# A change to a kernel

A Trainium2 kernel in raw Bass. Each change is traced through the code before it is run; then its result is given, and at the end why.

## The inputs

The reference program's inputs, by name, type and shape:

~~~text
L0_attn_x: float32 [1, 2048, 128]
L0_attn_Wk: float32 [128, 128]
L0_attn_Wv: float32 [128, 128]
L0_attn_Wr: float32 [128, 128]
L0_attn_Wo: float32 [128, 128]
L0_attn_time_decay: float32 [128]
L0_attn_time_first: float32 [128]
L0_attn_mix_k: float32 [1, 1, 128]
L0_attn_mix_v: float32 [1, 1, 128]
L0_attn_mix_r: float32 [1, 1, 128]
L0_ffn_router_w: float32 [128, 8]
L0_ffn_w1: float32 [8, 128, 512]
L0_ffn_b1: float32 [8, 512]
L0_ffn_w2: float32 [8, 128, 512]
L0_ffn_b2: float32 [8, 512]
L0_ffn_w3: float32 [8, 512, 128]
L0_ffn_b3: float32 [8, 128]
~~~

## The kernel

This version passes the check below. Parts that the changes do not touch are left out, as marked.

~~~python
import concourse.bass as bass
from concourse import mybir
from contextlib import ExitStack
def rwkv_time_mix_then_routed_moe(
    nc: bass.Bass,
    x_d: bass.AP,
    wkT_d: bass.AP,
    wvT_d: bass.AP,
    wrT_d: bass.AP,
    woT_d: bass.AP,
    cols_d: bass.AP,
    router_d: bass.AP,
    wexp_d: bass.AP,
    b1_d: bass.AP,
    b2_d: bass.AP,
    b3_d: bass.AP,
    out_d: bass.AP,
):
    f32, f32r, i32 = mybir.dt.float32, mybir.dt.float32r, mybir.dt.int32
    ALU = mybir.AluOpType
    ACT = mybir.ActivationFunctionType
    AXX = mybir.AxisListType.X
    P = 128
    T, C = x_d.shape
    E = router_d.shape[1]
    F = b1_d.shape[1]
    K = 2
    NT = T // P
    CT = 4
    CW = CT * P
    NC = T // CW
    NF = F // P
    WE = 3 * F
    NS = K * T // P + E - 1
    NSP = NS + NS % 2
    KN = K * NT
    EPS = 1e-5
    NEG = -1e38
    NB3 = E * C // P
    SKIP = 2 * K * T
    xn2_d = nc.dram_tensor("xn2_rows", (T, C), f32, kind="Internal").ap()
    z_d = nc.dram_tensor("expert_rows", (K * T, C), f32, kind="Internal").ap()
    bias_d = nc.dram_tensor("bias_rows", (3, 2, E * F), f32, kind="Internal").ap()
    with ExitStack() as ctx:
        def sb(name, shape, dt=f32):
            return ctx.enter_context(nc.sbuf_tensor(name, shape, dt))
        def sem(name):
            return ctx.enter_context(nc.semaphore(name))
        ident = sb("ident", [P, P])
        ones = sb("ones", [P, P])
        before = sb("before", [P, P])
# ... lines 52 to 62 left out
        router = sb("router", [C, E])
# ... lines 64 to 83 left out
        psum = [ctx.enter_context(nc.psum_tensor(f"bank{i}", [P, 512], f32)) for i in range(8)]
# ... lines 85 to 99 left out
        k_ready, v_ready, absr, er_ready, softplus_ready, logsig_ready = (
            sem("k_ready"), sem("v_ready"), sem("absr"), sem("er_ready"), sem("softplus_ready"), sem("logsig_ready"))
        state_pad, m_ready, a_ready, b_ready, d_ready, dmin_ready, dmax_ready = (
            sem("state_pad"), sem("m_ready"), sem("a_ready"), sem("b_ready"), sem("d_ready"),
            sem("dmin_ready"), sem("dmax_ready"))
        ea_ready, eb_ready, e1_ready, e2_ready = sem("ea_ready"), sem("eb_ready"), sem("e1_ready"), sem("e2_ready")
        pv_ready, num_ready, den_ready, n1_ready, n2_ready, n_ready, q1_ready = (
            sem("pv_ready"), sem("num_ready"), sem("den_ready"), sem("n1_ready"), sem("n2_ready"),
            sem("n_ready"), sem("q1_ready"))
        lnq_ready, scale_log, scale_ready, rwkv_ready = (
            sem("lnq_ready"), sem("scale_log"), sem("scale_ready"), sem("rwkv_ready"))
        o_psum, x2_ready = sem("o_psum"), sem("x2_ready")
        xn2_ready, xn2_out = ([sem(f"{n}{c}") for c in range(NC)] for n in ("xn2_ready", "xn2_out"))
        xn2T_psum, xn2T_ready, logits_psum = sem("xn2T_psum"), sem("xn2T_ready"), sem("logits_psum")
# ... lines 114 to 126 left out
        def sp(name, shape, dt=f32):
            return phase.enter_context(nc.sbuf_tensor(name, shape, dt))
        with ExitStack() as phase:
# ... lines 130 to 137 left out
            ea = sp("ea", [C, 2, CW])
            eb = sp("eb", [C, 2, CW])
            e1 = sp("e1", [C, 2, CW])
            e2 = sp("e2", [C, 2, CW])
            qq = sp("qq", [C, 2, CW])
            xn2 = sp("xn2", [P, 2, CT, C])
            xn2T = sp("xn2T", [C, CW])
        late = ctx.enter_context(ExitStack())
        phase = late
        bias = sp("bias", [P, E * F], f32r)
        with ExitStack() as phase:
            onehot = sp("onehot", [P, KN, P], f32r)
            hi_oh = sp("hi_oh", [P, KN, NSP])
# ... lines 151 to 181 left out
            hid = sp("hid", [P, 2, F])
            hh = sp("hh", [P, 2, F], f32r)
            hl = sp("hl", [P, 2, F], f32r)
            yrow = sp("yrow", [P, 2, C])
            zrow = sp("zrow", [P, K, NT, C])
        block = ctx.enter_context(nc.Block())
        ps_T, ps_K, ps_V, ps_O, ps_T2, ps_L = psum[0:6]
        ps_R = psum[6:8]
        pe_rows, pe_y = psum[0], psum[7]
        pe_h1, pe_h2, pe_hT = psum[1:3], psum[3:5], psum[5:7]
        def tiles(buf, c):
            return buf[:, c * CT:(c + 1) * CT]
        def ln_tiles(g):
            if g < 2:
                return slice(CT, NT) if g else slice(0, CT)
            return slice(NT + (g - 2) * CT, NT + (g - 1) * CT)
        def ln_count(g):
            return ln_tiles(g).stop
        def raw_blocks(e):
            raw = w_raw[:, e % 2]
            return (raw[:, 0:2 * F].rearrange("p (b f) -> p b f", f=F),
                    raw[:, 2 * F:].rearrange("p (b c) -> p b c", c=C))
        def split_blocks(e):
            at = e * 2 * WE
            up = w_two[:, at:at + 4 * F].rearrange("p (b h f) -> p h b f", h=2, f=F)
            down = w_two[:, at + 4 * F:at + 2 * WE].rearrange("p (b h c) -> p h b c", h=2, c=C)
            return (up[:, 0], up[:, 1]), (down[:, 0], down[:, 1])
        @block.sync
        def _(sp):
            def load_weights(e):
                if e >= 2:
                    sp.wait_ge(wlo_ready, e - 1)
                sp.dma_start(w_raw[:, e % 2], wexp_d[:, e]).then_inc(w_in[e % 2], 16)
            def load_tokens(c):
                sp.dma_start(tiles(xs, c), x_d.rearrange("(n p) c -> p n c", p=P)[:, c * CT:(c + 1) * CT])\
                  .then_inc(x_in[c], 16)
# ... lines 218 to 225 left out
            load_weights(1)
            sp.dma_start(router[:], router_d).then_inc(router_in, 16)
            sp.dma_start(b_raw[:, 0], b1_d.rearrange("e (q f) -> (e q) f", q=P // E)).then_inc(bias_in, 16)
            sp.dma_start(b_raw[:, 1], b2_d.rearrange("e (q f) -> (e q) f", q=P // E)).then_inc(bias_in, 16)
# ... lines 230 to 258 left out
            for c in range(NC):
                sp.wait_ge(out_ready, c + 1)
                sp.dma_start(out_d.rearrange("(n p) c -> p n c", p=P)[:, c * CT:(c + 1) * CT], tiles(xs, c))\
                  .then_inc(out_stored, 16)
            sp.wait_ge(out_stored, 16 * NC)
        @block.gpsimd
        def _(pool):
            g = nc.gpsimd
            g.memset(eps[:], EPS).then_inc(pool_step, 1)
            g.memset(ident[:], 0.0).then_inc(pool_step, 1)
            g.memset(ones[:], 1.0).then_inc(pool_step, 1)
            pool.wait_ge(pool_step, 3)
            g.affine_select(out=ident[:], in_=ident[:], compare_op=ALU.not_equal, fill=1.0, base=0,
                            pattern=[[-1, P]], channel_multiplier=1).then_inc(pool_step, 1)
            g.affine_select(out=before[:], in_=ones[:], compare_op=ALU.is_gt, fill=0.0, base=0,
                            pattern=[[1, P]], channel_multiplier=-1).then_inc(pool_step, 1)
            g.iota(iota_f[:], pattern=[[1, P]], base=0, channel_multiplier=0,
                   allow_small_or_imprecise_dtypes=True).then_inc(pool_step, 1)
            g.iota(pair_id[:], pattern=[[P, KN]], base=1, channel_multiplier=1,
                   allow_small_or_imprecise_dtypes=True).then_inc(pool_step, 1)
            pool.wait_ge(pool_step, 7)
            g.engine_nop().then_inc(ident_ready, 1)
            g.memset(xnT[:, 0:1], 0.0).then_inc(xnT_pad, 1)
            g.memset(mst[:, 0:1], NEG).then_inc(state_pad, 1)
            g.memset(num[:, 0:1], 0.0).then_inc(state_pad, 1)
            g.memset(den[:, 0:1], 0.0).then_inc(state_pad, 1)
            n = 7
            for i in range(3):
                g.affine_select(out=sel_tmp[:], in_=ones[:], compare_op=ALU.is_ge, fill=0.0, base=-2 * i,
                                pattern=[[0, P]], channel_multiplier=1).then_inc(pool_step, 1)
                n += 1
                pool.wait_ge(pool_step, n)
                g.affine_select(out=sel[i][:], in_=sel_tmp[:], compare_op=ALU.is_ge, fill=0.0, base=2 * i + 1,
                                pattern=[[0, P]], channel_multiplier=-1).then_inc(pool_step, 1)
                n += 1
                pool.wait_ge(pool_step, n)
            g.engine_nop().then_inc(consts_ready, 1)
            pool.wait_ge(bhi_ready, 1)
            g.tensor_tensor(b_lo[:], b_raw[:], b_hi[:].bitcast(f32), ALU.subtract).then_inc(blo_ready, 1)
            def weights_lo(e):
                pool.wait_ge(whi_ready, e + 1)
                for whole, (hi, lo) in zip(raw_blocks(e), split_blocks(e)):
                    last = g.tensor_tensor(lo, whole, hi.bitcast(f32), ALU.subtract)
                last.then_inc(wlo_ready, 1)
            def state_exponents(c):
                b, now, prev = c % 2, slice(1 + c * CW, 1 + (c + 1) * CW), slice(c * CW, (c + 1) * CW)
                pool.wait_ge(m_ready, c + 1)
                if c >= 2:
                    pool.wait_ge(den_ready, c - 1)
                    pool.wait_ge(num_ready, c - 1)
                g.tensor_tensor(ea[:, b], mst[:, prev], mst[:, now], ALU.subtract).then_inc(a_ready, 1)
                g.tensor_tensor(eb[:, b], kk[:, b], mst[:, now], ALU.subtract).then_inc(b_ready, 1)
            def state_value(c):
                b = c % 2
                pool.wait_ge(eb_ready, c + 1)
                pool.wait_ge(v_ready, c + 1)
                pool.wait_ge(d_ready, c + 1)
                g.tensor_tensor(kk[:, b], eb[:, b], vv[:, b], ALU.mult).then_inc(pv_ready, 1)
            def current_share(c):
                b = c % 2
                pool.wait_ge(e2_ready, c + 1)
                g.tensor_tensor(vv[:, b], e2[:, b], vv[:, b], ALU.mult).then_inc(n2_ready, 1)
            def add_shares(c):
                b = c % 2
                pool.wait_ge(n1_ready, c + 1)
                pool.wait_ge(n2_ready, c + 1)
                g.tensor_tensor(e1[:, b], e1[:, b], vv[:, b], ALU.add).then_inc(n_ready, 1)
            weights_lo(0)
            state_exponents(0)
            state_value(0)
            state_exponents(1)
            current_share(0)
            state_value(1)
            add_shares(0)
            current_share(1)
            add_shares(1)
            state_exponents(2)
            state_value(2)
            state_exponents(3)
            current_share(2)
            state_value(3)
            add_shares(2)
            current_share(3)
            weights_lo(1)
            add_shares(3)
            weights_lo(2)
            weights_lo(3)
            pool.wait_ge(o_psum, NC)
            g.memset(bias[:].bitcast(f32), 0.0).then_inc(bias_zero, 1)
            for e in range(4, E):
                weights_lo(e)
            def gather(j, p, waits=True):
                if waits:
                    pool.wait_ge(rowsT_psum, j - 1)
                    pool.sem_inc(pool_passed, 1)
                g.tensor_copy(gat_now[:, p:p + 1], gat_i[:, bass.ds(j, 1)]).then_inc(gat_ready, 1)
                pool.wait_ge(gat_ready, j + 1)
                pool.sem_inc(pool_passed, 1)
                g.indirect_dma_start(
                    out=rows[:, p], out_offset=None, in_=xn2_d,
                    in_offset=bass.IndirectOffsetOnAxis(ap=gat_now[:, p:p + 1], axis=0))\
                 .then_inc(rows_in[p], 16)
            def scatter(j, p):
                pool.wait_ge(y_ready, j + 1)
                pool.sem_inc(pool_passed, 1)
                g.tensor_copy(sca_now[:, p:p + 1], sca_i[:, bass.ds(j, 1)]).then_inc(sca_ready, 1)
                pool.wait_ge(sca_ready, j + 1)
                pool.sem_inc(pool_passed, 1)
                g.indirect_dma_start(
                    out=z_d, out_offset=bass.IndirectOffsetOnAxis(ap=sca_now[:, p:p + 1], axis=0),
                    in_=yrow[:, p], in_offset=None, bounds_check=K * T - 1, oob_is_err=False)\
                 .then_inc(y_out[p], 16)
            pool.wait_ge(idx_ready, 4)
            for c in range(NC):
                pool.wait_ge(xn2_out[c], 16)
            LAG = 5
            for j in range(LAG):
# ... lines 376 to 384 left out
        def _(act):
# ... lines 386 to 388 left out
            a.activation(wdec[:], cols[:, 0:1], ACT.Exp).then_inc(wdec_exp, 1)
            def inverse_root_guess(g):
                s, n = ln_tiles(g), g + 1
                act.wait_ge(aggr_ready, ln_count(g))
                act.wait_ge(ident_ready, 1)
                a.activation(lnv[:, s], mv[:, s, 1], ACT.Ln, bias=eps[:, 0:1]).then_inc(lnv_ready, 1)
                act.wait_ge(lnv_ready, n)
                a.activation(rstd0[:, s], lnv[:, s], ACT.Exp, scale=-0.5).then_inc(rstd0_ready, 1)
            def token_rows(c):
                act.wait_ge(nmr_ready, 1 + (c > 0))
                if c >= 2:
                    act.wait_ge(xnT_psum, c - 1)
                for t in range(c * CT, (c + 1) * CT):
                    last = a.activation(xn[:, c % 2, t % CT], xs[:, t], ACT.Identity, bias=nmr[:, t:t + 1],
                                        scale=rstd[:, t:t + 1])
                last.then_inc(xn_ready, 1)
            def token_columns(c):
                act.wait_ge(xnT_psum, c + 1)
                a.activation(xnT[:, 1 + c * CW:1 + (c + 1) * CW], ps_T[:], ACT.Copy).then_inc(xnT_ready, 1)
            def keys(c):
                act.wait_ge(k_psum, c + 1)
                if c >= 2:
                    act.wait_ge(num_ready, c - 1)
                a.activation(kk[:, c % 2], ps_K[:], ACT.Copy).then_inc(k_ready, 1)
            def values(c):
                act.wait_ge(v_psum, c + 1)
                if c >= 2:
                    act.wait_ge(n_ready, c - 1)
                a.activation(vv[:, c % 2], ps_V[:], ACT.Copy).then_inc(v_ready, 1)
            def receptance_magnitude(c):
                act.wait_ge(r_psum, c + 1)
                if c >= 2:
                    act.wait_ge(scale_log, c - 1)
                a.activation(rr[:, c % 2], ps_R[c % 2][:], ACT.Abs).then_inc(absr, 1)
            def receptance_exponential(c):
                act.wait_ge(absr, c + 1)
                a.activation(rr[:, c % 2], rr[:, c % 2], ACT.Exp, scale=-1.0).then_inc(er_ready, 1)
            def receptance_logarithm(c):
                act.wait_ge(er_ready, c + 1)
                a.activation(rr[:, c % 2], rr[:, c % 2], ACT.Ln, bias=1.0).then_inc(softplus_ready, 1)
            def weights_hi(e):
                act.wait_ge(w_in[e % 2], 16 * (e // 2 + 1))
                for whole, (hi, _) in zip(raw_blocks(e), split_blocks(e)):
                    last = a.activation(hi, whole, ACT.Copy)
                last.then_inc(whi_ready, 1)
            def decay_exponential(c):
                act.wait_ge(a_ready, c + 1)
                act.wait_ge(mix_ready, 2)
                a.activation(ea[:, c % 2], ea[:, c % 2], ACT.Exp, bias=wdec[:, 0:1]).then_inc(ea_ready, 1)
            def key_exponential(c):
                act.wait_ge(b_ready, c + 1)
                a.activation(eb[:, c % 2], eb[:, c % 2], ACT.Exp).then_inc(eb_ready, 1)
            def past_exponential(c):
                act.wait_ge(dmax_ready, c + 1)
                a.activation(e1[:, c % 2], e1[:, c % 2], ACT.Exp, scale=-1.0).then_inc(e1_ready, 1)
            def current_exponential(c):
                act.wait_ge(dmin_ready, c + 1)
                a.activation(e2[:, c % 2], e2[:, c % 2], ACT.Exp).then_inc(e2_ready, 1)
            def denominator_logarithm(c):
                act.wait_ge(qsum_ready, c + 1)
                a.activation(qq[:, c % 2], qq[:, c % 2], ACT.Ln).then_inc(lnq_ready, 1)
            def output_scale(c):
                act.wait_ge(scale_log, c + 1)
                a.activation(qq[:, c % 2], qq[:, c % 2], ACT.Exp).then_inc(scale_ready, 1)
            def second_rows(c):
                act.wait_ge(nmr_ready, 3 + c)
                for t in range(c * CT, (c + 1) * CT):
                    last = a.activation(xn2[:, c % 2, t % CT], xs[:, t], ACT.Identity,
                                        bias=nmr[:, NT + t:NT + t + 1], scale=rstd[:, NT + t:NT + t + 1])
                last.then_inc(xn2_ready[c], 1)
            def second_columns(c):
                act.wait_ge(xn2T_psum, c + 1)
                if c >= 1:
                    act.wait_ge(logits_psum, c)
                a.activation(xn2T[:], ps_T2[:], ACT.Copy).then_inc(xn2T_ready, 1)
            inverse_root_guess(0)
            token_rows(0)
            weights_hi(0)
            token_columns(0)
            inverse_root_guess(1)
            act.wait_ge(bias_in, 48)
            act.wait_ge(bias_pad, 1)
            a.activation(b_hi[:], b_raw[:], ACT.Copy).then_inc(bhi_ready, 1)
            keys(0)
            token_rows(1)
            values(0)
            token_rows(2)
            token_columns(1)
            decay_exponential(0)
            key_exponential(0)
            past_exponential(0)
            receptance_magnitude(0)
            keys(1)
            current_exponential(0)
            receptance_exponential(0)
            values(1)
            receptance_logarithm(0)
            decay_exponential(1)
            token_rows(3)
            key_exponential(1)
            token_columns(2)
            past_exponential(1)
            denominator_logarithm(0)
            receptance_magnitude(1)
            receptance_exponential(1)
            current_exponential(1)
            output_scale(0)
            receptance_logarithm(1)
            keys(2)
            token_columns(3)
            denominator_logarithm(1)
            values(2)
            output_scale(1)
            keys(3)
            decay_exponential(2)
            key_exponential(2)
            past_exponential(2)
            receptance_magnitude(2)
            receptance_exponential(2)
            current_exponential(2)
            decay_exponential(3)
            key_exponential(3)
            receptance_logarithm(2)
            values(3)
            current_exponential(3)
            denominator_logarithm(2)
            receptance_magnitude(3)
            past_exponential(3)
            receptance_exponential(3)
            output_scale(2)
            receptance_logarithm(3)
            denominator_logarithm(3)
            weights_hi(1)
            inverse_root_guess(2)
            second_rows(0)
            output_scale(3)
            inverse_root_guess(3)
            weights_hi(2)
            second_columns(0)
            second_rows(1)
            inverse_root_guess(4)
            second_columns(1)
            weights_hi(3)
            inverse_root_guess(5)
            second_columns(2)
            weights_hi(4)
            second_columns(3)
            weights_hi(5)
            act.wait_ge(route, 2)
            a.activation(pr[:], pr[:], ACT.Exp).then_inc(exp_ready, 1)
            for e in range(6, E):
                weights_hi(e)
            act.preload_act_table_set("silu_and_others")
            def x_hi(j, p, first=False):
                act.wait_ge(rowsT_psum, j + 1)
                if not first:
                    act.wait_ge(h2_psum, j - 1)
                a.activation(xh[:, p], pe_rows[:, 0:P], ACT.Copy).then_inc(xh_ready, 1)
            def silu_of(j, p, first=False):
                act.wait_ge(h1_psum, j + 1)
                if not first:
                    act.wait_ge(hid_ready, j - 1)
                a.activation(silu[:, p], pe_h1[p][:], ACT.Silu).then_inc(silu_ready, 1)
            def hid_hi(j, p, first=False):
                act.wait_ge(hidT_psum, j + 1)
                if not first:
                    act.wait_ge(y_psum, j - 1)
                a.activation(hh[:, p], pe_hT[p][:], ACT.Copy).then_inc(hh_ready, 1)
            x_hi(0, 0, first=True)
            x_hi(1, 1, first=True)
# ... lines 559 to 577 left out
        def _(dve):
            v = nc.vector
            def statistics(g):
                s, n = ln_tiles(g), ln_count(g)
                for t in range(s.start, s.stop):
                    v.bn_stats(stats[:, t], xs[:, t % NT]).then_inc(stats_ready, 1)
            def aggregate(g):
                s, n = ln_tiles(g), ln_count(g)
                dve.wait_ge(stats_ready, n)
                for t in range(s.start, s.stop):
                    v.bn_aggr(mv[:, t], stats[:, t]).then_inc(aggr_ready, 1)
            def newton_step(g):
                s, n = ln_tiles(g), g + 1
                dve.wait_ge(rstd0_ready, n)
                v.scalar_tensor_tensor(nwt[:, s], rstd0[:, s], -0.5, rstd0[:, s], ALU.mult, ALU.mult)\
                 .then_inc(newton, 1)
                dve.wait_ge(newton, 2 * n - 1)
                v.scalar_tensor_tensor(nwt[:, s], mv[:, s, 1], EPS, nwt[:, s], ALU.add, ALU.mult).then_inc(newton, 1)
                dve.wait_ge(newton, 2 * n)
                v.scalar_tensor_tensor(rstd[:, s], nwt[:, s], 1.5, rstd0[:, s], ALU.add, ALU.mult)\
                 .then_inc(rstd_ready, 1)
                dve.wait_ge(rstd_ready, n)
                v.scalar_tensor_tensor(nmr[:, s], mv[:, s, 0], -1.0, rstd[:, s], ALU.mult, ALU.mult)\
                 .then_inc(nmr_ready, 1)
            def prepare_decay():
                dve.wait_ge(wdec_exp, 1)
                v.tensor_scalar(wdec[:], wdec[:], -1.0, None, ALU.mult).then_inc(mix_ready, 1)
                v.memset(wdec_row[:], 0.0).then_inc(mix_ready, 1)
                dve.wait_ge(mix_ready, 2)
                v.tensor_scalar(wdec_row[:], wdec_row[:], wdec[:, 0:1], None, ALU.add).then_inc(mix_ready, 1)
            def prepare_projections():
                v.tensor_scalar(omix[:], cols[:, 2:5], -1.0, 1.0, ALU.mult, ALU.add).then_inc(mix_ready, 1)
                dve.wait_ge(mix_ready, 4)
                dve.wait_ge(proj_in, 64)
                for i in range(3):
                    v.tensor_scalar(wcur[:, i], wT[:, i], cols[:, 2 + i:3 + i], None, ALU.mult).then_inc(wscaled, 1)
                    v.tensor_scalar(wprev[:, i], wT[:, i], omix[:, i:i + 1], None, ALU.mult).then_inc(wscaled, 1)
            def span(c):
                return slice(1 + c * CW, 1 + (c + 1) * CW), slice(c * CW, (c + 1) * CW)
            def running_maximum(c):
                now, prev = span(c)
                dve.wait_ge(k_ready, c + 1)
                v.tensor_tensor_scan(mst[:, now], wdec_row[:], kk[:, c % 2], mst[:, c * CW:c * CW + 1],
                                     ALU.add, ALU.max).then_inc(m_ready, 1)
            def output_exponent(c):
                now, prev = span(c)
                dve.wait_ge(m_ready, c + 1)
                if c >= 2:
                    dve.wait_ge(o_psum, c - 1)
                v.scalar_tensor_tensor(e1[:, c % 2], kk[:, c % 2], cols[:, 1:2], mst[:, prev], ALU.add, ALU.subtract)\
                 .then_inc(d_ready, 1)
            def d_min(c):
                dve.wait_ge(d_ready, c + 1)
                if c >= 2:
                    dve.wait_ge(n2_ready, c - 1)
                v.tensor_scalar(e2[:, c % 2], e1[:, c % 2], 0.0, None, ALU.min).then_inc(dmin_ready, 1)
            def d_max(c):
                v.tensor_scalar(e1[:, c % 2], e1[:, c % 2], 0.0, None, ALU.max).then_inc(dmax_ready, 1)
            def denominator(c):
                now, prev = span(c)
                dve.wait_ge(ea_ready, c + 1)
                dve.wait_ge(eb_ready, c + 1)
                v.tensor_tensor_scan(den[:, now], ea[:, c % 2], eb[:, c % 2], den[:, c * CW:c * CW + 1],
                                     ALU.mult, ALU.add).then_inc(den_ready, 1)
            def numerator(c):
                now, prev = span(c)
                dve.wait_ge(pv_ready, c + 1)
                v.tensor_tensor_scan(num[:, now], ea[:, c % 2], kk[:, c % 2], num[:, c * CW:c * CW + 1],
                                     ALU.mult, ALU.add).then_inc(num_ready, 1)
            def past_denominator(c):
                now, prev = span(c)
                dve.wait_ge(e1_ready, c + 1)
                dve.wait_ge(den_ready, c + 1)
                v.tensor_tensor(qq[:, c % 2], e1[:, c % 2], den[:, prev], ALU.mult).then_inc(q1_ready, 1)
            def output_denominator(c):
                dve.wait_ge(q1_ready, c + 1)
                dve.wait_ge(e2_ready, c + 1)
                v.tensor_tensor(qq[:, c % 2], e2[:, c % 2], qq[:, c % 2], ALU.add).then_inc(qsum_ready, 1)
            def past_numerator(c):
                now, prev = span(c)
                dve.wait_ge(num_ready, c + 1)
                v.tensor_tensor(e1[:, c % 2], e1[:, c % 2], num[:, prev], ALU.mult).then_inc(n1_ready, 1)
            def log_sigmoid(c):
                dve.wait_ge(softplus_ready, c + 1)
                v.scalar_tensor_tensor(rr[:, c % 2], ps_R[c % 2][:], 0.0, rr[:, c % 2], ALU.min, ALU.subtract)\
                 .then_inc(logsig_ready, 1)
            def output_scale_log(c):
                dve.wait_ge(lnq_ready, c + 1)
                dve.wait_ge(logsig_ready, c + 1)
                v.tensor_tensor(qq[:, c % 2], rr[:, c % 2], qq[:, c % 2], ALU.subtract).then_inc(scale_log, 1)
            def output(c):
                dve.wait_ge(scale_ready, c + 1)
                dve.wait_ge(n_ready, c + 1)
                v.tensor_tensor(e1[:, c % 2], e1[:, c % 2], qq[:, c % 2], ALU.mult).then_inc(rwkv_ready, 1)
            def residual(c):
                dve.wait_ge(o_psum, c + 1)
                v.tensor_tensor(tiles(xs, c), ps_O[:].rearrange("p (t c) -> p t c", c=C), tiles(xs, c),
                                ALU.add).then_inc(x2_ready, 1)
            def second_statistics(c):
                dve.wait_ge(x2_ready, c + 1)
                statistics(2 + c)
            def second_rows(c):
                dve.wait_ge(nmr_ready, 3 + c)
                dve.wait_ge(xn2_out[c - 2], 16)
                dve.wait_ge(xn2T_psum, c - 1)
                for t in range(c * CT, (c + 1) * CT):
                    last = v.tensor_scalar(xn2[:, c % 2, t % CT], xs[:, t], rstd[:, NT + t:NT + t + 1],
                                           nmr[:, NT + t:NT + t + 1], ALU.mult, ALU.add)
                last.then_inc(xn2_ready[c], 1)
            dve.wait_ge(x_in[0], 16)
            statistics(0)
# ... lines 689 to 699 left out
            dve.wait_ge(state_pad, 3)
            running_maximum(0)
            output_exponent(0)
            d_min(0)
            d_max(0)
            denominator(0)
            past_denominator(0)
            running_maximum(1)
            output_exponent(1)
            d_min(1)
            output_denominator(0)
            numerator(0)
            past_numerator(0)
            d_max(1)
            log_sigmoid(0)
            denominator(1)
            past_denominator(1)
            output_scale_log(0)
            numerator(1)
            output_denominator(1)
            output(0)
            log_sigmoid(1)
            past_numerator(1)
            running_maximum(2)
            output_scale_log(1)
            output_exponent(2)
            output(1)
            d_min(2)
            residual(0)
            d_max(2)
            running_maximum(3)
            denominator(2)
            past_denominator(2)
            output_exponent(3)
            numerator(2)
            d_min(3)
            past_numerator(2)
            output_denominator(2)
            denominator(3)
            d_max(3)
            log_sigmoid(2)
            output_scale_log(2)
            past_denominator(3)
            output_denominator(3)
            numerator(3)
            log_sigmoid(3)
            second_statistics(0)
            aggregate(2)
            residual(1)
            past_numerator(3)
            output(2)
            newton_step(2)
            second_statistics(1)
            output_scale_log(3)
            aggregate(3)
            residual(2)
            output(3)
            newton_step(3)
            second_statistics(2)
            residual(3)
            aggregate(4)
            second_statistics(3)
            newton_step(4)
            second_rows(2)
            aggregate(5)
            newton_step(5)
            second_rows(3)
            n = [0]
            def step(ins):
                n[0] += 1
                ins.then_inc(route, 1)
                dve.wait_ge(route, n[0])
            def over_e(t):
                return t.unsqueeze(2).broadcast_to([P, NT, E])
            logits = ps_L[:, 0:NT * E].rearrange("p (n e) -> p n e", e=E)
            dve.wait_ge(logits_psum, NC)
            step(v.tensor_reduce(red[:], logits, AXX, ALU.max))
            step(v.tensor_tensor(pr[:], logits, over_e(red[:]), ALU.subtract))
# ... lines 778 to 793 left out
            v.tensor_tensor(mask[:], oh[0][:].rearrange("p n e -> p e n"), oh[1][:].rearrange("p n e -> p e n"),
                            ALU.add).then_inc(mask_ready, 1)
            dve.wait_ge(rank_psum, 1)
            flat = "p e n -> p (e n)"
            step(v.tensor_copy(tot[:].rearrange(flat), ps_K[:, 0:E * NT]))
            step(v.tensor_tensor_scan(incl[:].rearrange(flat), keep[:].rearrange(flat), tot[:].rearrange(flat),
                                      0.0, ALU.mult, ALU.add))
            step(v.tensor_tensor(pos[:], incl[:], tot[:], ALU.subtract))
            step(v.tensor_tensor(pos[:].rearrange(flat), ps_T2[:, 0:E * NT], pos[:].rearrange(flat), ALU.add))
            step(v.tensor_scalar(tcount[:], iota_f[:, 0:NT].unsqueeze(1).broadcast_to([P, E, NT]), float(P), None,
                                 ALU.mult))
            step(v.tensor_tensor(tcount[:], incl[:, :, NT - 1:NT].broadcast_to([P, E, NT]), tcount[:], ALU.is_gt))
            step(v.tensor_reduce(ntile[:], tcount[:], AXX, ALU.add))
            step(v.tensor_tensor_scan(tend[:], ones[:, 0:E], ntile[:], 0.0, ALU.mult, ALU.add))
            step(v.tensor_tensor(tbase[:], tend[:], ntile[:], ALU.subtract))
# ... lines 809 to 838 left out
            def x_lo(j, p):
                dve.wait_ge(xh_ready, j + 1)
                v.tensor_tensor(xl[:, p], pe_rows[:, 0:P], xh[:, p].bitcast(f32), ALU.subtract)\
                 .then_inc(xl_ready, 1)
            def hidden(j, p, first=False):
                dve.wait_ge(silu_ready, j + 1)
                dve.wait_ge(h2_psum, j + 1)
                if not first:
                    dve.wait_ge(hidT_psum, j - 1)
                v.tensor_tensor(hid[:, p], silu[:, p], pe_h2[p][:], ALU.mult).then_inc(hid_ready, 1)
            def hid_lo(j, p):
                dve.wait_ge(hh_ready, j + 1)
                v.tensor_tensor(hl[:, p], pe_hT[p][:], hh[:, p].bitcast(f32), ALU.subtract).then_inc(hl_ready, 1)
            def y_copy(j, p, scattered=None):
                dve.wait_ge(y_psum, j + 1)
                if scattered is not None:
                    dve.wait_ge(y_out[p], scattered)
                v.tensor_reduce(yrow[:, p], pe_y[:, 0:2 * C].rearrange("p (h c) -> p c h", h=2), AXX, ALU.add)\
                 .then_inc(y_ready, 1)
# ... lines 858 to 885 left out
            for c in range(NC):
                dve.wait_ge(z_in[c], 16 * K)
                for k in range(K):
                    for t in range(c * CT, (c + 1) * CT):
                        last = v.scalar_tensor_tensor(xs[:, t], zrow[:, k, t], gates[:, k, t:t + 1], xs[:, t],
                                                      ALU.mult, ALU.add)
                        last.then_inc(mixed, 1)
                    if k == 0:
                        dve.wait_ge(mixed, 2 * CT * c + CT)
# ... lines 895 to 897 left out
        def _(pe):
            m = nc.tensor
            pe.wait_ge(ident_ready, 1)
            for _ in range(16):
                m.matmul(ps_O[:, 0:P], ident[:], ident[:], start=True, stop=True)
            def rows_to_channels(c):
                pe.wait_ge(xn_ready, c + 1)
                if c:
                    pe.wait_ge(xnT_ready, c)
                for t in range(CT):
                    last = m.transpose(ps_T[:, t * P:(t + 1) * P], xn[:, c % 2, t], ident[:])
                last.then_inc(xnT_psum, 1)
            def project(c, w):
                bank, done, free, n = ((ps_K, k_psum, k_ready, c), (ps_V, v_psum, v_ready, c),
                                       (ps_R[c % 2], r_psum, logsig_ready, c - 1))[w]
                pe.wait_ge(xnT_ready, c + 1)
                if n >= 1:
                    pe.wait_ge(free, n)
                m.matmul(bank[:], wcur[:, w], xnT[:, 1 + c * CW:1 + (c + 1) * CW], start=True, stop=False)
                m.matmul(bank[:], wprev[:, w], xnT[:, c * CW:(c + 1) * CW], start=False, stop=True).then_inc(done, 1)
            KEYS, VALUES, RECEPTANCES = range(3)
            def project_output(c):
                pe.wait_ge(rwkv_ready, c + 1)
                if c:
                    pe.wait_ge(x2_ready, c)
                for t in range(CT):
                    last = m.matmul(ps_O[:, t * C:(t + 1) * C], e1[:, c % 2, t * P:(t + 1) * P], wT[:, 3],
                                    start=True, stop=True)
                last.then_inc(o_psum, 1)
            def second_to_channels(c):
                pe.wait_ge(xn2_ready[c], 1)
                if c:
                    pe.wait_ge(xn2T_ready, c)
                for t in range(CT):
                    last = m.transpose(ps_T2[:, t * P:(t + 1) * P], xn2[:, c % 2, t], ident[:])
                last.then_inc(xn2T_psum, 1)
            def router_logits(c):
                pe.wait_ge(xn2T_ready, c + 1)
                for t in range(CT):
                    n = (c * CT + t) * E
                    last = m.matmul(ps_L[:, n:n + E], xn2T[:, t * P:(t + 1) * P], router[:], start=True, stop=True)
                last.then_inc(logits_psum, 1)
            rows_to_channels(0)
            pe.wait_ge(wscaled, 6)
            pe.wait_ge(xnT_pad, 1)
            project(0, KEYS)
            project(0, VALUES)
            project(0, RECEPTANCES)
            rows_to_channels(1)
            project(1, KEYS)
            project(1, VALUES)
            project(1, RECEPTANCES)
            rows_to_channels(2)
            project(2, KEYS)
            rows_to_channels(3)
            project(2, VALUES)
            project_output(0)
            project(3, KEYS)
            project(2, RECEPTANCES)
            project_output(1)
            project(3, VALUES)
            project(3, RECEPTANCES)
            project_output(2)
            pe.wait_ge(router_in, 16)
            second_to_channels(0)
            project_output(3)
            router_logits(0)
            for c in range(1, NC):
                second_to_channels(c)
                router_logits(c)
            pe.wait_ge(mask_ready, 1)
            m.matmul(ps_K[:, 0:E * NT], ones[:], mask[:].rearrange("p e n -> p (e n)"), start=True, stop=True)
            m.matmul(ps_T2[:, 0:E * NT], before[:], mask[:].rearrange("p e n -> p (e n)"), start=True, stop=True)\
             .then_inc(rank_psum, 1)
            pe.wait_ge(onehot_hi, 1)
            for kn in range(KN):
                if kn % (KN // 4) == 0:
                    pe.wait_ge(onehot_lo, kn // (KN // 4) + 1)
                last = m.matmul(ps_L[:, 256:256 + NSP], onehot[:, kn], hi_id[:, kn], start=kn == 0, stop=kn == KN - 1)
            last.then_inc(idx_psum, 1)
            def expert_of(j):
                _, (e,) = nc.values_load_multi_w_load_instructions(
                    te_i[0:1, bass.ds(j, 1)], engines=[mybir.EngineType.PE], min_val=0, max_val=E - 1,
                    skip_runtime_bounds_check_because="it is a count over E - 1 comparisons")
                return e
            def rows_T(j, p, landed, first=False):
                pe.wait_ge(rows_in[p], landed)
                if not first:
                    pe.wait_ge(xl_ready, j)
                m.transpose(pe_rows[:, 0:P], rows[:, p], ident[:]).then_inc(rowsT_psum, 1)
            def up(j, p, first=False):
                e = expert_of(j)
                pe.wait_ge(xl_ready, j + 1)
                for h, (bank, done, free) in enumerate(((pe_h1, h1_psum, silu_ready), (pe_h2, h2_psum, hid_ready))):
                    if not first:
                        pe.wait_ge(free, j - 1)
                    hi, lo = (w_two[:, bass.ds(e * (2 * WE) + (2 * h + i) * F, F)] for i in range(2))
                    m.matmul(bank[p][:], sel[h][:], bias[:, bass.ds(e * F, F)], start=True, stop=False)
                    m.matmul(bank[p][:], xh[:, p], hi, start=False, stop=False)
                    m.matmul(bank[p][:], xh[:, p], lo, start=False, stop=False)
                    m.matmul(bank[p][:], xl[:, p], hi, start=False, stop=True)\
                     .then_inc(done, 1)
            def hid_T(j, p, first=False):
                pe.wait_ge(hid_ready, j + 1)
                if not first:
                    pe.wait_ge(hl_ready, j - 1)
                for f in range(NF):
                    last = m.transpose(pe_hT[p][:, f * P:(f + 1) * P], hid[:, p, f * P:(f + 1) * P], ident[:])
                last.then_inc(hidT_psum, 1)
            def down(j, p, first=False):
                e = expert_of(j)
                pe.wait_ge(hl_ready, j + 1)
                if not first:
                    pe.wait_ge(y_ready, j)
                for f in range(NF):
                    part = slice(f * P, (f + 1) * P)
# ... lines 1014 to 1048 left out
def kernel(**inputs):
# ... lines 1050 to 1053 left out
    B, T, C = a["L0_attn_x"].shape
    E, H, F = a["L0_ffn_w1"].shape
    P = 128
# ... lines 1057 to 1073 left out
    for name, v in laid.items():
        v = np.ascontiguousarray(v)
        arrays[f"in_{name}"] = v
        args.append(nc.dram_tensor(f"in_{name}", v.shape, mybir.dt.from_np(v.dtype), kind="ExternalInput").ap())
    args.append(nc.dram_tensor("out_0", (T, C), mybir.dt.float32, kind="ExternalOutput").ap())
# ... lines 1079 to 1082 left out
~~~

## The check

Each version is built for the chip and then run in the instruction-level simulator with its race detector on. The run must end, and the outputs must be finite and agree with the reference within bounds. A version can fail by a data race, a semaphore race, a deadlock, NaN or inf, wrong values, a read of memory that it has not written, or a refusal by the build. The simulator fills memory that was never written with NaN and refuses most reads of bytes that still belong to an earlier tile.

## Change 1, to the kernel above

~~~diff
--- before.py
+++ after.py
@@ -141,7 +141,7 @@
             e2 = sp("e2", [C, 2, CW])
             qq = sp("qq", [C, 2, CW])
             xn2 = sp("xn2", [P, 2, CT, C])
-            xn2T = sp("xn2T", [C, CW])
+            xn2T = sp("xn2T", [C, 2, CW])
         late = ctx.enter_context(ExitStack())
         phase = late
         bias = sp("bias", [P, E * F], f32r)
@@ -185,7 +185,8 @@
             yrow = sp("yrow", [P, 2, C])
             zrow = sp("zrow", [P, K, NT, C])
         block = ctx.enter_context(nc.Block())
-        ps_T, ps_K, ps_V, ps_O, ps_T2, ps_L = psum[0:6]
+        ps_T, ps_K, ps_V, ps_O, ps_rank, ps_L = psum[0:6]
+        ps_T2 = (ps_rank, ps_T)
         ps_R = psum[6:8]
         pe_rows, pe_y = psum[0], psum[7]
         pe_h1, pe_h2, pe_hT = psum[1:3], psum[3:5], psum[5:7]
@@ -300,14 +301,20 @@
                 for whole, (hi, lo) in zip(raw_blocks(e), split_blocks(e)):
                     last = g.tensor_tensor(lo, whole, hi.bitcast(f32), ALU.subtract)
                 last.then_inc(wlo_ready, 1)
-            def state_exponents(c):
-                b, now, prev = c % 2, slice(1 + c * CW, 1 + (c + 1) * CW), slice(c * CW, (c + 1) * CW)
+            def key_exponent(c):
+                b = c % 2
+                pool.wait_ge(m_ready, c + 1)
+                if c >= 2:
+                    pool.wait_ge(den_ready, c - 1)
+                g.tensor_tensor(eb[:, b], kk[:, b], mst[:, 1 + c * CW:1 + (c + 1) * CW], ALU.subtract)\
+                 .then_inc(b_ready, 1)
+            def decay_exponent(c):
                 pool.wait_ge(m_ready, c + 1)
                 if c >= 2:
                     pool.wait_ge(den_ready, c - 1)
                     pool.wait_ge(num_ready, c - 1)
-                g.tensor_tensor(ea[:, b], mst[:, prev], mst[:, now], ALU.subtract).then_inc(a_ready, 1)
-                g.tensor_tensor(eb[:, b], kk[:, b], mst[:, now], ALU.subtract).then_inc(b_ready, 1)
+                g.tensor_tensor(ea[:, c % 2], mst[:, c * CW:(c + 1) * CW], mst[:, 1 + c * CW:1 + (c + 1) * CW],
+                                ALU.subtract).then_inc(a_ready, 1)
             def state_value(c):
                 b = c % 2
                 pool.wait_ge(eb_ready, c + 1)
@@ -318,34 +325,45 @@
                 b = c % 2
                 pool.wait_ge(e2_ready, c + 1)
                 g.tensor_tensor(vv[:, b], e2[:, b], vv[:, b], ALU.mult).then_inc(n2_ready, 1)
+            def output_scale_log(c):
+                b = c % 2
+                pool.wait_ge(lnq_ready, c + 1)
+                pool.wait_ge(logsig_ready, c + 1)
+                g.tensor_tensor(qq[:, b], rr[:, b], qq[:, b], ALU.subtract).then_inc(scale_log, 1)
             def add_shares(c):
                 b = c % 2
                 pool.wait_ge(n1_ready, c + 1)
                 pool.wait_ge(n2_ready, c + 1)
                 g.tensor_tensor(e1[:, b], e1[:, b], vv[:, b], ALU.add).then_inc(n_ready, 1)
             weights_lo(0)
-            state_exponents(0)
+            key_exponent(0)
+            decay_exponent(0)
             state_value(0)
-            state_exponents(1)
+            key_exponent(1)
+            decay_exponent(1)
             current_share(0)
+            output_scale_log(0)
             state_value(1)
             add_shares(0)
             current_share(1)
+            output_scale_log(1)
             add_shares(1)
-            state_exponents(2)
+            key_exponent(2)
+            decay_exponent(2)
+            decay_exponent(3)
             state_value(2)
-            state_exponents(3)
+            key_exponent(3)
             current_share(2)
+            output_scale_log(2)
             state_value(3)
             add_shares(2)
             current_share(3)
+            output_scale_log(3)
+            add_shares(3)
             weights_lo(1)
-            add_shares(3)
-            weights_lo(2)
-            weights_lo(3)
             pool.wait_ge(o_psum, NC)
             g.memset(bias[:].bitcast(f32), 0.0).then_inc(bias_zero, 1)
-            for e in range(4, E):
+            for e in range(2, E):
                 weights_lo(e)
             def gather(j, p, waits=True):
                 if waits:
@@ -458,81 +476,81 @@
                 last.then_inc(xn2_ready[c], 1)
             def second_columns(c):
                 act.wait_ge(xn2T_psum, c + 1)
-                if c >= 1:
-                    act.wait_ge(logits_psum, c)
-                a.activation(xn2T[:], ps_T2[:], ACT.Copy).then_inc(xn2T_ready, 1)
+                if c >= 2:
+                    act.wait_ge(logits_psum, c - 1)
+                a.activation(xn2T[:, c % 2], ps_T2[c % 2][:], ACT.Copy).then_inc(xn2T_ready, 1)
             inverse_root_guess(0)
             token_rows(0)
+            token_columns(0)
             weights_hi(0)
-            token_columns(0)
             inverse_root_guess(1)
             act.wait_ge(bias_in, 48)
             act.wait_ge(bias_pad, 1)
             a.activation(b_hi[:], b_raw[:], ACT.Copy).then_inc(bhi_ready, 1)
+            token_rows(1)
             keys(0)
-            token_rows(1)
-            values(0)
             token_rows(2)
             token_columns(1)
-            decay_exponential(0)
+            values(0)
             key_exponential(0)
             past_exponential(0)
+            decay_exponential(0)
+            keys(1)
             receptance_magnitude(0)
-            keys(1)
             current_exponential(0)
             receptance_exponential(0)
-            values(1)
             receptance_logarithm(0)
-            decay_exponential(1)
             token_rows(3)
             key_exponential(1)
+            denominator_logarithm(0)
+            decay_exponential(1)
             token_columns(2)
+            values(1)
             past_exponential(1)
-            denominator_logarithm(0)
             receptance_magnitude(1)
             receptance_exponential(1)
             current_exponential(1)
             output_scale(0)
             receptance_logarithm(1)
             keys(2)
+            denominator_logarithm(1)
             token_columns(3)
-            denominator_logarithm(1)
-            values(2)
-            output_scale(1)
-            keys(3)
-            decay_exponential(2)
-            key_exponential(2)
-            past_exponential(2)
             receptance_magnitude(2)
             receptance_exponential(2)
+            output_scale(1)
             current_exponential(2)
+            keys(3)
+            past_exponential(2)
+            decay_exponential(2)
+            values(2)
+            key_exponential(2)
+            receptance_logarithm(2)
             decay_exponential(3)
-            key_exponential(3)
-            receptance_logarithm(2)
             values(3)
             current_exponential(3)
             denominator_logarithm(2)
+            key_exponential(3)
             receptance_magnitude(3)
             past_exponential(3)
             receptance_exponential(3)
+            receptance_logarithm(3)
             output_scale(2)
-            receptance_logarithm(3)
             denominator_logarithm(3)
             weights_hi(1)
             inverse_root_guess(2)
+            output_scale(3)
             second_rows(0)
-            output_scale(3)
             inverse_root_guess(3)
+            second_rows(1)
+            second_columns(0)
+            inverse_root_guess(4)
+            inverse_root_guess(5)
+            second_columns(1)
             weights_hi(2)
-            second_columns(0)
-            second_rows(1)
-            inverse_root_guess(4)
-            second_columns(1)
+            second_columns(2)
+            second_columns(3)
             weights_hi(3)
-            inverse_root_guess(5)
-            second_columns(2)
             weights_hi(4)
-            second_columns(3)
             weights_hi(5)
             act.wait_ge(route, 2)
             a.activation(pr[:], pr[:], ACT.Exp).then_inc(exp_ready, 1)
@@ -661,10 +679,6 @@
                 dve.wait_ge(softplus_ready, c + 1)
                 v.scalar_tensor_tensor(rr[:, c % 2], ps_R[c % 2][:], 0.0, rr[:, c % 2], ALU.min, ALU.subtract)\
                  .then_inc(logsig_ready, 1)
-            def output_scale_log(c):
-                dve.wait_ge(lnq_ready, c + 1)
-                dve.wait_ge(logsig_ready, c + 1)
-                v.tensor_tensor(qq[:, c % 2], rr[:, c % 2], qq[:, c % 2], ALU.subtract).then_inc(scale_log, 1)
             def output(c):
                 dve.wait_ge(scale_ready, c + 1)
                 dve.wait_ge(n_ready, c + 1)
@@ -703,65 +717,61 @@
             d_min(0)
             d_max(0)
             denominator(0)
+            running_maximum(1)
             past_denominator(0)
-            running_maximum(1)
             output_exponent(1)
             d_min(1)
             output_denominator(0)
             numerator(0)
-            past_numerator(0)
             d_max(1)
             log_sigmoid(0)
+            past_numerator(0)
             denominator(1)
             past_denominator(1)
-            output_scale_log(0)
             numerator(1)
             output_denominator(1)
             output(0)
             log_sigmoid(1)
+            running_maximum(2)
             past_numerator(1)
-            running_maximum(2)
-            output_scale_log(1)
             output_exponent(2)
-            output(1)
             d_min(2)
             residual(0)
             d_max(2)
+            output(1)
             running_maximum(3)
+            second_statistics(0)
+            output_exponent(3)
             denominator(2)
             past_denominator(2)
-            output_exponent(3)
+            d_min(3)
+            output_denominator(2)
+            log_sigmoid(2)
             numerator(2)
-            d_min(3)
+            d_max(3)
+            denominator(3)
             past_numerator(2)
-            output_denominator(2)
-            denominator(3)
-            d_max(3)
-            log_sigmoid(2)
-            output_scale_log(2)
             past_denominator(3)
             output_denominator(3)
             numerator(3)
             log_sigmoid(3)
-            second_statistics(0)
+            residual(1)
+            output(2)
+            past_numerator(3)
             aggregate(2)
-            residual(1)
-            past_numerator(3)
-            output(2)
+            second_statistics(1)
             newton_step(2)
-            second_statistics(1)
-            output_scale_log(3)
-            aggregate(3)
             residual(2)
             output(3)
+            aggregate(3)
+            second_statistics(2)
             newton_step(3)
-            second_statistics(2)
             residual(3)
             aggregate(4)
             second_statistics(3)
+            aggregate(5)
             newton_step(4)
             second_rows(2)
-            aggregate(5)
             newton_step(5)
             second_rows(3)
             n = [0]
@@ -799,7 +809,7 @@
             step(v.tensor_tensor_scan(incl[:].rearrange(flat), keep[:].rearrange(flat), tot[:].rearrange(flat),
                                       0.0, ALU.mult, ALU.add))
             step(v.tensor_tensor(pos[:], incl[:], tot[:], ALU.subtract))
-            step(v.tensor_tensor(pos[:].rearrange(flat), ps_T2[:, 0:E * NT], pos[:].rearrange(flat), ALU.add))
+            step(v.tensor_tensor(pos[:].rearrange(flat), ps_rank[:, 0:E * NT], pos[:].rearrange(flat), ALU.add))
             step(v.tensor_scalar(tcount[:], iota_f[:, 0:NT].unsqueeze(1).broadcast_to([P, E, NT]), float(P), None,
                                  ALU.mult))
             step(v.tensor_tensor(tcount[:], incl[:, :, NT - 1:NT].broadcast_to([P, E, NT]), tcount[:], ALU.is_gt))
@@ -926,16 +936,16 @@
                 last.then_inc(o_psum, 1)
             def second_to_channels(c):
                 pe.wait_ge(xn2_ready[c], 1)
-                if c:
-                    pe.wait_ge(xn2T_ready, c)
+                if c >= 2:
+                    pe.wait_ge(xn2T_ready, c - 1)
                 for t in range(CT):
-                    last = m.transpose(ps_T2[:, t * P:(t + 1) * P], xn2[:, c % 2, t], ident[:])
+                    last = m.transpose(ps_T2[c % 2][:, t * P:(t + 1) * P], xn2[:, c % 2, t], ident[:])
                 last.then_inc(xn2T_psum, 1)
             def router_logits(c):
                 pe.wait_ge(xn2T_ready, c + 1)
                 for t in range(CT):
                     n = (c * CT + t) * E
-                    last = m.matmul(ps_L[:, n:n + E], xn2T[:, t * P:(t + 1) * P], router[:], start=True, stop=True)
+                    last = m.matmul(ps_L[:, n:n + E], xn2T[:, c % 2, t * P:(t + 1) * P], router[:], start=True, stop=True)
                 last.then_inc(logits_psum, 1)
             rows_to_channels(0)
             pe.wait_ge(wscaled, 6)
@@ -950,24 +960,27 @@
             rows_to_channels(2)
             project(2, KEYS)
             rows_to_channels(3)
-            project(2, VALUES)
+            project(2, RECEPTANCES)
             project_output(0)
             project(3, KEYS)
-            project(2, RECEPTANCES)
+            project(2, VALUES)
             project_output(1)
             project(3, VALUES)
             project(3, RECEPTANCES)
             project_output(2)
+            project_output(3)
             pe.wait_ge(router_in, 16)
             second_to_channels(0)
-            project_output(3)
+            second_to_channels(1)
             router_logits(0)
-            for c in range(1, NC):
-                second_to_channels(c)
-                router_logits(c)
+            router_logits(1)
+            second_to_channels(2)
+            second_to_channels(3)
+            router_logits(2)
+            router_logits(3)
             pe.wait_ge(mask_ready, 1)
             m.matmul(ps_K[:, 0:E * NT], ones[:], mask[:].rearrange("p e n -> p (e n)"), start=True, stop=True)
-            m.matmul(ps_T2[:, 0:E * NT], before[:], mask[:].rearrange("p e n -> p (e n)"), start=True, stop=True)\
+            m.matmul(ps_rank[:, 0:E * NT], before[:], mask[:].rearrange("p e n -> p (e n)"), start=True, stop=True)\
              .then_inc(rank_psum, 1)
             pe.wait_ge(onehot_hi, 1)
             for kn in range(KN):
~~~

### Trace

1. Hunks in order.
 - `xn2T` becomes `[C, 2, CW]`.
 - Bank 4 is renamed `ps_rank`, and `ps_T2 = (ps_rank, ps_T)`, so bank 0 joins the second transposes.
 - Pool: `state_exponents` splits into `key_exponent` and `decay_exponent`, `output_scale_log` arrives, `decay_exponent(3)` precedes `state_value(2)`, and `weights_lo(2)`, `weights_lo(3)` follow the `bias` memset.
 - ACT: `second_columns` alternates halves with looser waits, and calls are reordered.
 - DVE: `output_scale_log` leaves, calls are reordered, and the rank read uses `ps_rank`.
 - PE: transposes alternate banks, logits read `xn2T[:, c % 2]`, and projections, output projections and logits are reordered.

2. Does `key_exponent` without `num_ready` overwrite `eb` early? At c=2 it writes `eb[:, 0]`. `denominator(0)` read it, closed by `den_ready >= 1`. `state_value(0)` on Pool also read it. The remaining wait `m_ready >= 3` needs `running_maximum(2)`, hence `k_ready >= 3`; `keys(2)` waits `num_ready >= 1`, and `numerator(0)` waits `pv_ready >= 1`. That closes the read. At c=3 the same chain runs through `num_ready >= 2`. `decay_exponent` keeps both waits for `ea`.

3. Is the moved `output_scale_log` legal and ordered? `rr` and `qq` are SBUF, so Pool may read them. It waits `lnq_ready` and `logsig_ready` at c+1. ACT's `output_scale` and `receptance_magnitude` still wait `scale_log`. `past_denominator(2)` overwrites `qq[:, 0]` after `output(0)`, which waited `scale_ready >= 1`, behind the Pool write.

4. Do DVE scans lose the wait on their initial column? On DVE, same-engine read-after-write needs a wait or an explicit drain; the Trainium skill's VectorE page warns of stale reads with no semaphore between two consecutive DVE ops. For `mst`, `output_exponent(c-1)` waits `m_ready >= c` before each `running_maximum(c)`, c=1, 2 and 3. For `den`, `past_denominator(2)` waits 3 before `denominator(3)`; earlier pairs match. For `num`, `past_numerator(2)` waits 3 before `numerator(3)`; `past_numerator(0)` and `(1)` precede the others. `past_numerator` reads `e1` after its `past_denominator` waited `e1_ready`. These reads close.

5. First trip, for deadlock. ACT `token_rows(1)` now precedes `keys(0)` and needs `nmr_ready >= 2`. No printed call after `running_maximum(0)` makes that second increment, so it comes from the omitted DVE prelude. ACT runs `values(0)` after `token_columns(1)`; PE reaches `rows_to_channels(1)` after chunk 0's projections, which need no `v_ready`. ACT `denominator_logarithm(0)` needs `output_denominator(0)`, which needs `e2_ready >= 1`, already issued. DVE `denominator(1)` needs `ea_ready >= 2`; ACT issues it after that logarithm.

6. Chunk 1 to 2. ACT `output_scale(0)` needs Pool's `output_scale_log(0)`, behind `current_share(0)`, and DVE's `log_sigmoid(0)`, which precedes `denominator(1)`. `output(0)` then gets `scale_ready` 1 and `n_ready` 1. `receptance_magnitude(2)` needs `r_psum >= 3`; PE now issues `project(2, RECEPTANCES)` right after `rows_to_channels(3)`, needing `logsig_ready >= 1`. `current_exponential(2)` needs `d_min(2)`, whose exponent needs `o_psum >= 1`. PE gives that before `project(3, KEYS)`. No cycle appears.

7. Does early `decay_exponent(3)` block Pool for ever? It needs `m_ready >= 4`. DVE must pass `residual(0)` and `output(1)` first: `add_shares(1)` and `output_scale_log(1)` are already ahead on Pool, and ACT runs `output_scale(1)` before `keys(3)`. `keys(3)` needs `project(3, KEYS)`, which needs `k_ready >= 3`. Nothing needs `state_value(2)`. ACT's `decay_exponential(3)` is then met. `values(3)` needs `project_output(1)`, fed by `output(1)`, and `project(3, VALUES)`, fed by `v_ready >= 3`; `values(2)` is earlier.

8. Last trip. `current_exponential(3)` needs `d_min(3)`, behind `past_denominator(2)` and `o_psum >= 2`: available. `past_exponential(3)` needs `d_max(3)`, behind `numerator(2)` and `log_sigmoid(2)`, fed by Pool `state_value(2)` and ACT `receptance_logarithm(2)`, both ahead. Pool `output_scale_log(2)` gets `lnq_ready` 3 before `state_value(3)`. `output_scale(3)` sits behind `inverse_root_guess(2)`, which needs 20 aggregates; DVE issues `aggregate(2)` before `output(3)`. `inverse_root_guess(5)` needs 32, and `aggregate(5)` precedes `newton_step(4)`, whose guess is earlier on ACT. This stage progresses.

9. Bank 0 reuse: can transpose 1 meet `token_columns(3)`? PE passed `xnT_ready >= 4` for `project(3, KEYS)`. Transpose 2 into bank 4 waits `xn2T_ready >= 1`, transpose 3 into bank 0 waits 2. The rank matmul follows `router_logits(3)`, which waited 4. That is bank-wide ordering, as the Trainium skill's PSUM page demands.

10. `xn2T` halves: `second_columns(2)` waits `logits_psum >= 1`, `second_columns(3)` waits 2, so each half's reader is finished. Logits wait `xn2T_ready >= c + 1`. PE issues logits 0 and 1 before transposes 2 and 3; ACT's columns 0 and 1 need only rows 0 and 1, so no loop. `xn2` slots on DVE remain guarded by `xn2T_psum` and `xn2_out`.

11. Space and aliasing. Growth is 2 KiB per partition at the end of the early phase; the total cannot be formed with lines left out. `bias` starts where it did, and its memset still waits `o_psum >= NC`. At that point all four `output` calls have finished, which stand behind the exponent, scan and share work. Later Pool row buffers are used after `idx_ready` and all `xn2_out` waits; the remaining late allocations are partly left out.

12. Weights. Can the sync queue close a loop? `load_weights(4)` needs `wlo_ready >= 3`, hence `weights_hi(2)`, now behind `second_columns(1)`: it needs only ACT-made rows 0 and 1. `load_weights(5)` needs `weights_hi(3)`, now behind `second_columns(3)`, hence DVE rows 2 and 3 and `xn2_out[0]`, `xn2_out[1]`. A sync queue placing that load ahead of the first two row stores would hang. Lines 230 to 258 are left out; no printed line shows that placement. Correction to a possible further worry: Pool's `weights_lo(2)` behind `o_psum >= 4` does not wait on any row store.

13. Weighing. All printed dependencies close. The riskiest new access is the second transpose into bank 0 and its `xn2T` half, closed by the earlier `xnT_ready >= 4`, `xn2T_ready >= c - 1` and `logits_psum >= c - 1`. The residual risk is a hang from the unseen order of weight loads and row stores. The forecast is a pass.

Verdict before the run: it passes the check (chance of passing: 80 in 100).

### Result

The version passed the check.

## Why change 1 passed

A near version failed with a data race:

~~~text
RaceCondition: Single-core race (core 0)
WRITE(mst) without proper synchronization with prior op READ(mst) which is Pool instruction #42, but this WRITE is only synchronized with Pool instructions through #39.
Prior Instruction I-191 :  PL TensorTensor wait:S[num_ready]>=2 out=[dt.float32@ea_set+512:[[1024, 128], [1, 512]]] in=[dt.float32@mst_set+1536:[[2049, 128], [1, 512]], dt.float32@mst_set+1537:[[2049, 128], [1, 512]]] op=AluOpType.subtract  update:S[a_ready]++1
[cut]
~~~

From that version to this one:

~~~diff
--- before.py
+++ after.py
@@ -310,4 +310,5 @@
                  .then_inc(b_ready, 1)
             def decay_exponent(c):
+                pool.wait_ge(m_ready, c + 1)
                 if c >= 2:
                     pool.wait_ge(den_ready, c - 1)
~~~

The fragile place is `decay_exponent(3)`, which Pool now issues before `key_exponent(3)`. It reads `mst` from columns 1536 and 1537, 512 wide. `running_maximum(3)` writes columns 1537 to 2048 and then increments `m_ready` to 4. The line that holds the read back is `pool.wait_ge(m_ready, c + 1)` inside `decay_exponent`, which asks for 4.

The near version differs only by lacking that line. Its message shows the read with `wait:S[num_ready]>=2`, operands `mst_set+1536` and `mst_set+1537`, and output `ea_set+512`: exactly `decay_exponent(3)`. The `den_ready` and `num_ready` waits for 2 cover only chunks 0 and 1. The writer is not named; it is likely `running_maximum(3)`, reaching the columns after an unordered Pool read. Chunks 0 to 2 were covered even there, because `key_exponent(c)` waits `m_ready` just ahead on Pool.

In the kernel before the change, `state_exponents` held one `m_ready` wait ahead of both subtractions. Splitting it and moving `decay_exponent(3)` ahead of `key_exponent(3)` required the wait in both halves. The deciding rule comes from the code and message: a cross-engine read must stand behind a wait, at the read or earlier on its engine, from which its producer's completion follows. The skill's overview likewise says engines synchronize only through semaphores. Behaviour of either version on a chip: not run.

The trace in hindsight. Step 7 came nearest: it read `m_ready >= 4` off `decay_exponent(3)`, but tested it only as a possible deadlock and never said which read it protects. Step 2 discussed the split and, for `decay_exponent`, named only "both waits for `ea`"; step 13 ranked bank 0 as riskiest. One statement is false as worded, step 7's "Nothing needs `state_value(2)`": `numerator(2)` waits `pv_ready >= 3`, which that call supplies. It does no harm, since `numerator(2)` follows `running_maximum(3)`. Steps 5, 11 and 12 rested partly on left-out lines; the pass settles, for the simulator, the doubts about the weight-load order and the late allocations.

To carry over. When a helper that waits once and then issues two reads is split and one half is moved ahead of the other, check that each half itself waits on the producer of what it reads, tracing the first chunk where their order flips.
